# A change to a kernel

A Trainium2 kernel in raw Bass. Each change is traced through the code before it is run; then its result is given, and at the end why.

## The inputs

From the reference program:

~~~python
kernel_name = 'mk_gps_d2_gnn_r8_18c931'
~~~

The reference program's inputs, by name, type and shape:

~~~text
x: float32 [6250, 256]
src: int32 [100000]
dst: int32 [100000]
edge_weight: float32 [100000]
L0_gnn_W_l: float32 [256, 256]
L0_gnn_b_l: float32 [256]
L0_gnn_W_r: float32 [256, 256]
L0_gnn_b_r: float32 [256]
L0_gnn_att: float32 [8, 32]
L0_gnn_bias: float32 [256]
L0_mix_Wq: float32 [256, 256]
L0_mix_bq: float32 [256]
L0_mix_Wk: float32 [256, 256]
L0_mix_bk: float32 [256]
L0_mix_Wv: float32 [256, 256]
L0_mix_bv: float32 [256]
L0_mix_Wfc: float32 [256, 256]
L0_mix_bfc: float32 [256]
L0_ffn_Wg: float32 [256, 8]
L0_ffn_bg: float32 [8]
L0_ffn_W1: float32 [8, 256, 512]
L0_ffn_b1: float32 [8, 512]
L0_ffn_W2: float32 [8, 512, 256]
L0_ffn_b2: float32 [8, 256]
L1_gnn_W1: float32 [256, 64]
L1_gnn_b1: float32 [64]
L1_gnn_W2: float32 [64, 256]
L1_gnn_b2: float32 [256]
L1_mix_w_qkv: float32 [256, 768]
L1_mix_b_qkv: float32 [768]
L1_mix_kln_g: float32 [32]
L1_mix_kln_b: float32 [32]
L1_mix_vln_g: float32 [32]
L1_mix_vln_b: float32 [32]
L1_mix_w1: float32 [256, 256]
L1_mix_b1: float32 [256]
L1_mix_w2: float32 [256, 256]
L1_mix_b2: float32 [256]
L1_ffn_gate_w: float32 [256, 8]
L1_ffn_gate_b: float32 [8]
L1_ffn_w1: float32 [8, 256, 1024]
L1_ffn_b1: float32 [8, 1024]
L1_ffn_w2: float32 [8, 1024, 256]
L1_ffn_b2: float32 [8, 256]
~~~

## The kernel

This version passes the check below. Parts that the changes do not touch are left out, as marked.

~~~python
from contextlib import ExitStack
import numpy as np
import concourse.bass as bass
from concourse import mybir
ALU = mybir.AluOpType
ACT = mybir.ActivationFunctionType
AX = mybir.AxisListType
F32 = mybir.dt.float32
I32 = mybir.dt.int32
U32 = mybir.dt.uint32
P = 128
N = 6250
D = 256
E = 100000
H = 8
HC = D // H
KC = D // P
NB = (N + P - 1) // P
LAST = N - (NB - 1) * P
NP = NB * P
NT = (E + P - 1) // P
EP = NT * P
GS = 8
NG = (NT + NB - 1 + GS - 1) // GS
NG += NG % 2
# ... lines 26 to 33 stand in the diff
MASKED = -1.0e30
EPS = 1e-5
SLOPE = 0.2
MH = 64
# ... lines 38 to 48 left out
        self.eng, self.sem, self.base, self.n, self.first = eng, sem, 0, 0, 0
    def did(self, ins):
        ins.then_inc(self.sem, 1)
        self.n += 1
    def sync(self):
        self.eng.wait_ge(self.sem, self.base + self.n)
    def begin(self, per):
        self.first, self.per, self.n = self.base + self.n, per, 0
# ... lines 57 to 61 left out
def pipeline(eng, count, unroll, *stages):
    stages = [(stage + (count,))[0:3] for stage in stages]
    most = max(lag for lag, _, _ in stages)
    def emit(k):
        for lag, work, n in stages:
            if 0 <= k - lag < n:
                work(k - lag, (k - lag) % unroll, (k - lag) // unroll)
    first = -(-most // unroll) + 1
    last = min(n for _, _, n in stages) // unroll
    if last - first < 2:
        first = last = 0
    for k in range(first * unroll):
        emit(k)
    if last > first:
        with eng.Fori(first, last) as i:
            for j in range(unroll):
                for lag, work, _ in stages:
                    work(i * unroll + (j - lag), (j - lag) % unroll, i + (j - lag) // unroll)
    for k in range(last * unroll, count + most):
        emit(k)
def at_least(k, n):
    return not isinstance(k, int) or k >= n
# ... lines 84 to 89 left out
def edge_steps(nc, m, a):
    with ExitStack() as ctx:
        def sb(name, shape, dt=F32):
            return ctx.enter_context(nc.sbuf_tensor("es_" + name, shape, dt))
# ... lines 94 to 103 left out
        ones = sb("ones", [1, P])
# ... lines 105 to 114 left out
        bint = sb("bint", [P, SJ], I32)
# ... lines 116 to 122 stand in the diff
        bank = [ps(f"bank{i}") for i in range(4)]
        copied, padset = m.sem("es_copied"), m.sem("es_padset")
        padded, endsin, planned = m.sem("es_padded"), m.sem("es_endsin"), m.sem("es_planned")
        spread, spreadback, ioted = m.sem("es_spread"), m.sem("es_spreadback"), m.sem("es_ioted")
        rowsin, stored, floats = m.sem("es_rowsin"), m.sem("es_stored"), m.sem("es_floats")
        turned, turnedback, chain = m.sem("es_turned"), m.sem("es_turnedback"), m.sem("es_chain")
        identset = m.sem("es_identset")
        zeroset, zeroed = m.sem("es_zeroset"), m.sem("es_zeroed")
        ndst, ZT = NT // 2, 16
        zeros = m.big1[:, 2 * CL - ZT * D:2 * CL]
        with nc.Block() as block:
            @block.sync
            def _(sp):
# ... lines 136 to 146 left out
                sp.dma_start(ends[:, 1, :], tiles[P - 1:P, :], allow_slow_non_contiguous=True).then_inc(endsin, 16)
                sp.wait_ge(planned, 2)
                sp.dma_start(m.btab_d.rearrange("(j p) -> p j", p=P), bint[:, :], allow_slow_non_contiguous=True).then_inc(stored, 16)
                sp.wait_ge(floats, 1)
# ... lines 151 to 157 stand in the diff
                n = 0
                for buf in (m.buf0_d, m.buf1_d):
                    rows = buf.shape[0] // P
                    for lo in range(0, rows, ZT):
# ... lines 162 to 167 stand in the diff
                nc.gpsimd.memset(m.ident[:, :], 0.0).then_inc(identset, 1)
                pool.wait_ge(identset, 1)
                nc.gpsimd.affine_select(out=m.ident[:, :], in_=m.ident[:, :], compare_op=ALU.not_equal, fill=1.0,
# ... lines 171 to 184 left out
            def _(dve):
# ... lines 186 to 230 left out
                nc.vector.tensor_copy(fs[:, :, :], rs[:, :, :]).then_inc(floats, 1)
                dve.wait_ge(floats, 1)
# ... lines 233 to 239 stand in the diff
            @block.tensor
            def _(pe):
                pe.wait_ge(spread, 1)
                for i in range(4):
                    last = nc.tensor.matmul(bank[i][:, 0:ndst], ones[:, :], row[:, i // 2, (i % 2) * ndst:(i % 2 + 1) * ndst],
                                            start=True, stop=True)
# ... lines 246 to 255 stand in the diff
def blocks_of(nc, m, engine, step, n):
# ... lines 257 to 279 left out
def project_nodes(nc, m, a):
    with ExitStack() as ctx:
# ... lines 282 to 305 stand in the diff
        xt_stored, xl_stored = [s["xtst0"], s["xtst1"]], [s["xlst0"], s["xlst1"]]
        with nc.Block() as block:
            @block.sync
            def _(sp):
                sp.wait_ge(s["padz"], 1)
                for q in range(4):
                    lo, hi = q * (NB - 1) // 4, (q + 1) * (NB - 1) // 4
# ... lines 313 to 326 stand in the diff
                    sp.dma_start(m.xnt_d[k] if isinstance(k, int) else m.xnt_d[bass.ds(k, 1)].rearrange("a p d -> (a p) d"),
                                 xt[:, u, :]).then_inc(xt_stored[u], 16)
                def store_xl(k, u, r):
                    sp.wait_ge(s["xl_back"], k + 1)
# ... lines 331 to 337 left out
            def _(pool):
# ... lines 339 to 342 left out
                pool.wait_ge(s["masked"], 2)
                nc.gpsimd.affine_select(out=attm[:, :, :], in_=attm[:, :, :], compare_op=ALU.is_ge, fill=0.0, base=HC - 1,
                                        pattern=[[-P, KC], [HC, H]], channel_multiplier=-1).then_inc(s["masked"], 1)
            @block.vector
# ... lines 347 to 371 stand in the diff
                c.did(ins)
                c.sync()
                finish_stats(dve, None, 0, nc, m, st, c, s["var"], s["std"])
# ... lines 375 to 380 left out
                def evacuate(k, u, r):
# ... lines 382 to 390 stand in the diff
                        dve.wait_ge(s["kv_used"], k - 1)
                    nc.vector.tensor_tensor(kv[:, u, :], kv_ps[u][:, :], bkv[:, :], ALU.add).then_inc(s["kv_back"], 1)
# ... lines 393 to 398 left out
            def _(act):
                finish_stats(None, act, 1, nc, m, st, None, s["var"], s["std"])
                def evacuate(k, u, r):
                    act.wait_ge(s["xt_made"], k + 1)
                    if at_least(k, 2):
                        act.wait_ge(s["kv_made"], k - 1)
                        act.wait_ge(xt_stored[u], 16 * r)
                    nc.scalar.copy(xt[:, u, :], xt_ps[u][:, 0:D]).then_inc(s["xt_ready"], 1)
# ... lines 407 to 423 stand in the diff
                        pe.wait_ge(s["xt_ready"], k - 1)
                    for q in range(KC):
                        last = nc.tensor.transpose(xt_ps[u][:, q * P:(q + 1) * P], xn[:, u, q * P:(q + 1) * P], m.ident[:, :])
# ... lines 427 to 433 stand in the diff
                        if not back and at_least(k, 2):
# ... lines 435 to 439 left out
                def sum_kv(k, u, r):
                    rows = LAST if isinstance(k, int) and k == NB - 1 else P
# ... lines 442 to 448 left out
def score_edges(nc, m, a):
    with ExitStack() as ctx:
        def sb(name, shape, dt=F32):
            return ctx.enter_context(nc.sbuf_tensor("se_" + name, shape, dt))
        def ps(name, shape):
            return ctx.enter_context(nc.psum_tensor("se_" + name, shape, F32))
# ... lines 455 to 473 stand in the diff
            @block.gpsimd
            def _(pool):
                def gather(h, u, r):
# ... lines 477 to 480 left out
                    nc.gpsimd.tensor_copy(idx[:, u, :], m.src[:, bass.ds(h * HS, HS)]).then_inc(s["indexed"], 1)
                    pool.wait_ge(s["indexed"], h + 1)
                    pool.sem_inc(s["issued"], 1)
                    for k in range(HS):
                        nc.gpsimd.indirect_dma_start(half_of(u)[:, k, :], None, table,
                                                     bass.IndirectOffsetOnAxis(ap=idx[:, u, k:k + 1], axis=0)).then_inc(landed[u], 16)
# ... lines 487 to 501 stand in the diff
            def _(dve):
                def one_hot(q, v, r):
# ... lines 504 to 508 left out
                    nc.vector.tensor_tensor(oh[:, u, :, :], m.iota[:, :].unsqueeze(1).to_broadcast([P, GS, P]),
                                            m.dl[:, bass.ds(g * GS, GS)].unsqueeze(2).to_broadcast([P, GS, P]),
                                            ALU.is_equal).then_inc(s["oh_ready"], 1)
                def add(q, v, r):
# ... lines 513 to 536 stand in the diff
                    if v % 2:
                        return
                    u, g, half = v // GP, 2 * r + v // GP, (v % GP) // 2
                    act.wait_ge(s["oht_made"], 2 * g + half + 1)
# ... lines 541 to 552 stand in the diff
                    if v % 2:
                        return
                    u, g, half = v // GP, 2 * r + v // GP, (v % GP) // 2
                    pe.wait_ge(s["oh_ready"], g + 1)
# ... lines 557 to 561 left out
                def expand(q, v, r):
                    u, k = v // GP, 2 * (v % GP)
                    g = 2 * r + v // GP
                    pe.wait_ge(s["oht_ready"], 2 * g + (v % GP) // 2 + 1)
                    if at_least(q, 2):
# ... lines 567 to 609 stand in the diff
        with nc.Block() as block:
            @block.vector
# ... lines 612 to 644 stand in the diff
                        c.did(V.tensor_tensor_scan(out, run[:, 0:CL], al, initial, ALU.add, ALU.max))
# ... lines 646 to 653 left out
                    V.tensor_copy(cols[:, 0:1], out[:, CL - 1:CL] if forward else out[:, 0:1]).then_inc(s["cols"], 1)
# ... lines 655 to 677 left out
                    V.tensor_copy(v if forward else v[:, :, ::-1], hc(rows[:, 1, :])).then_inc(s["rows"], 1)
# ... lines 679 to 682 left out
                for q in range(4):
                    o = slice(q * CL // 4, (q + 1) * CL // 4)
                    V.tensor_tensor(al[:, o], al[:, o], key[:, o], ALU.subtract).then_inc(s["exps"], 1)
                for q in range(NQ4):
                    dve.wait_ge(s["unturned"], q + 1)
                    V.tensor_copy(exv[:, :, 4 * q:4 * q + 4, :].rearrange("p c j h -> p j c h"),
# ... lines 689 to 709 stand in the diff
                        last = nc.tensor.matmul(bank[0][0:1, i * P:(i + 1) * P], cols[:, i:i + 1], m.ident[:, :], start=True, stop=True)
                    last.then_inc(s["rowps"], 1)
                    pe.wait_ge(s["rows"], turn + 1)
                    nc.tensor.matmul(bank[1][:, 0:1], rows[:, 2, :], m.ones[0:1, 0:1], start=True, stop=True).then_inc(s["colps"], 1)
# ... lines 714 to 721 left out
def aggregate_edges(nc, m, a):
    with ExitStack() as ctx:
        def sb(name, shape, dt=F32):
            return ctx.enter_context(nc.sbuf_tensor("ae_" + name, shape, dt))
        v = sb("v", [P, 3, GS, AW])
        oh = sb("oh", [P, 2, GS, P])
        bank = [ctx.enter_context(nc.psum_tensor(f"ae_bank{i}", [P, 512], F32)) for i in range(8)]
        acc = m.big1[:, 0:NB * AW].rearrange("p (b d) -> p b d", d=AW)
        m.acc = acc
        acc1 = m.big0[:, 0:NB * AW].rearrange("p (b d) -> p b d", d=AW)
        s = {n: m.sem("ae_" + n) for n in "in0 in1 in2 oh_ready low_ready high_ready ex_ready summed added zeroed".split()}
        landed = [s["in0"], s["in1"], s["in2"]]
        LOW = 3
        U = 6
        def exps(g, k0, k1):
            return m.ex[:, bass.ds((g * GS + k0) * H, (k1 - k0) * H)].rearrange("p (k h) -> p k h", h=H)
# ... lines 738 to 740 left out
        with nc.Block() as block:
            @block.sync
            def _(sp):
                sp.wait_ge(s["zeroed"], 2)
                def load(g, w, r):
# ... lines 746 to 759 stand in the diff
                def scale_high(g, w, r):
                    pool.wait_ge(landed[w % 3], 32 * (2 * r + w // 3 + 1))
                    x, ex = scaled(w % 3, g, LOW, GS)
                    nc.gpsimd.tensor_tensor(x, x, ex, ALU.mult).then_inc(s["high_ready"], 1)
                pipeline(pool, NG, U, (0, scale_high))
# ... lines 765 to 771 stand in the diff
                def prepare(g, w, r):
# ... lines 773 to 778 left out
                    x, ex = scaled(w % 3, g, 0, LOW)
                    V.tensor_tensor(x, x, ex, ALU.mult).then_inc(s["low_ready"], 1)
                def add(g, w, r):
                    blocks = blocks_of(nc, m, mybir.EngineType.DVE, g * GS, GS)
# ... lines 783 to 808 left out
def of_block(t, k):
    return t[:, bass.ds(k, 1), :].rearrange("p a d -> p (a d)")
def finish_attention(nc, m, a):
    with ExitStack() as ctx:
        def sb(name, shape, dt=F32):
            return ctx.enter_context(nc.sbuf_tensor("fa_" + name, shape, dt))
# ... lines 815 to 820 left out
        rden = sb("rden", [P, NB, H])
        xs, xt = sb("xs", [P, 2, D]), sb("xt", [P, 2, D])
        xb, ga = sb("xb", [P, 2, D]), sb("ga", [P, 2, D])
        bank = [ctx.enter_context(nc.psum_tensor(f"fa_bank{i}", [P, 512], F32)) for i in range(6)]
# ... lines 825 to 827 left out
        with nc.Block() as block:
# ... lines 829 to 863 left out
            @block.vector
# ... lines 865 to 872 stand in the diff
                c.did(V.reciprocal(m.dinv[:, :], m.tmp1[:, :]))
                dve.wait_ge(s["masked"], 1 + 2 * P // HC)
# ... lines 875 to 906 left out
                def stats(k, u, r):
# ... lines 908 to 952 left out
        def sb(name, shape, dt=F32):
            return ctx.enter_context(nc.sbuf_tensor(f"r{layer}_" + name, shape, dt))
# ... lines 955 to 957 left out
        mask1, mask2, both = sb("mask1", [P, NB, NE]), sb("mask2", [P, NB, NE]), sb("both", [P, NB, NE])
# ... lines 959 to 966 left out
        bank = [ctx.enter_context(nc.psum_tensor(f"r{layer}_bank{i}", [P, 512], F32)) for i in range(6)]
# ... lines 968 to 1000 left out
                        nc.gpsimd.tensor_copy(didx[:, u, e, :], m.slots[:, e, bass.ds(g * 7, 7)]).then_inc(s["indexed"], 1)
                    pool.wait_ge(s["d_ready"], 7 * g + 7)
                    pool.sem_inc(s["issued"], 1)
                    pool.wait_ge(s["indexed"], pairs * (g + 1))
                    pool.sem_inc(s["issued"], 1)
# ... lines 1006 to 1127 left out
                def evacuate(k, u, r):
                    act.wait_ge(s["xt_made"], k + 1)
                    if at_least(k, 2):
                        act.wait_ge(s["g_made"], k - 1)
                    nc.scalar.copy(xt[:, u, :], bank[u][:, 0:D]).then_inc(s["xt_ready"], 1)
# ... lines 1133 to 1162 left out
        def sb(name, shape, dt=F32):
            return ctx.enter_context(nc.sbuf_tensor("e0_" + name, shape, dt))
# ... lines 1165 to 1171 left out
        bank = [ctx.enter_context(nc.psum_tensor(f"e0_bank{i}", [P, 512], F32)) for i in range(8)]
# ... lines 1173 to 1229 left out
                def evacuate(j, u, r):
                    act.wait_ge(s["xt_made"], j + 1)
                    if at_least(j, 2):
                        act.wait_ge(s["h_made"], j - 1)
                    nc.scalar.copy(xt[:, u, :], xt_ps[u][:, 0:D]).then_inc(s["xt_ready"], 1)
# ... lines 1235 to 1284 left out
        def sb(name, shape, dt=F32):
            return ctx.enter_context(nc.sbuf_tensor("s1_" + name, shape, dt))
        w1 = sb("w1", [P, KC, MH])
        xn, xt = sb("xn", [P, 2, D]), sb("xt", [P, 2, D])
        bank = [ctx.enter_context(nc.psum_tensor(f"s1_bank{i}", [P, 512], F32)) for i in range(4)]
# ... lines 1290 to 1321 left out
                def evacuate(k, u, r):
                    act.wait_ge(s["xt_made"], k + 1)
                    if at_least(k, 2):
                        act.wait_ge(s["h_made"], k - 1)
                        act.wait_ge(xt_stored[u], 16 * r)
                    nc.scalar.copy(xt[:, u, :], bank[u][:, 0:D]).then_inc(s["xt_ready"], 1)
# ... lines 1328 to 1350 left out
        def sb(name, shape, dt=F32):
            return ctx.enter_context(nc.sbuf_tensor(f"v{which}_" + name, shape, dt))
        NR = NG // 2
        idx, rows = sb("idx", [P, 2, GS], U32), sb("rows", [P, 2, GS, MH])
        oh = sb("oh", [P, 2, GS, P])
        xt = sb("xt", [P, D])
        bank = [ctx.enter_context(nc.psum_tensor(f"v{which}_bank{i}", [P, 512], F32)) for i in range(8)]
        s = {n: m.sem(f"v{which}_" + n) for n in "indexed issued in0 in1 oh_ready summed added zeroed xt_in weights".split()}
        landed = [s["in0"], s["in1"]]
        table = m.t_d.rearrange("b p n -> (b p) n")
        if which == 0:
            wkv, bkv = sb("wkv", [P, KC, 2, H, HC]), sb("bkv", [P, 2, H, HC])
            wmean, bmean = sb("wmean", [P, KC, 2, H]), sb("bmean", [P, 2, H])
            kvb, sq = sb("kvb", [P, 2, H, HC]), sb("sq", [P, 2, H, HC])
            var, std, rstd = sb("var", [P, 2, H]), sb("std", [P, 2, H]), sb("rstd", [P, 2, H])
# ... lines 1366 to 1381 left out
                    nc.gpsimd.tensor_copy(idx[:, u, :], m.src[:, bass.ds(g * GS, GS)]).then_inc(s["indexed"], 1)
                    pool.wait_ge(s["indexed"], g + 1)
                    pool.sem_inc(s["issued"], 1)
# ... lines 1385 to 1563 left out
        def sb(name, shape, dt=F32):
            return ctx.enter_context(nc.sbuf_tensor("fm_" + name, shape, dt))
# ... lines 1566 to 1650 left out
        def sb(name, shape, dt=F32):
            return ctx.enter_context(nc.sbuf_tensor("fc_" + name, shape, dt))
        w2, ut, us = sb("w2", [MH + 1, D]), sb("ut", [MH + 1, 2, P]), sb("us", [P, 2, MH])
        bank = [ctx.enter_context(nc.psum_tensor(f"fc_bank{i}", [P, 512], F32)) for i in range(4)]
# ... lines 1655 to 1680 left out
                def evacuate(k, u, r):
                    act.wait_ge(s["ut_made"], k + 1)
                    if at_least(k, 2):
                        act.wait_ge(s["made"], k - 1)
                    nc.scalar.copy(ut[0:MH, u, :], bank[u][0:MH, 0:P]).then_inc(s["ut_ready"], 1)
# ... lines 1686 to 1697 left out
                    nc.tensor.matmul(bank[2 + u][:, 0:D], ut[:, u, :], w2[:, :], start=True, stop=True).then_inc(s["made"], 1)
# ... lines 1699 to 1701 left out
def experts1(nc, m, a):
    with ExitStack() as ctx:
        def sb(name, shape, dt=F32):
            return ctx.enter_context(nc.sbuf_tensor("e1_" + name, shape, dt))
# ... lines 1706 to 1715 left out
        bank = [ctx.enter_context(nc.psum_tensor(f"e1_bank{i}", [P, 512], F32)) for i in range(8)]
# ... lines 1717 to 1719 left out
        with nc.Block() as block:
# ... lines 1721 to 1775 left out
            def _(pe):
                def turn(j, v, r):
# ... lines 1778 to 1808 left out
def combine_experts(nc, m, a, layer):
    with ExitStack() as ctx:
        def sb(name, shape, dt=F32):
            return ctx.enter_context(nc.sbuf_tensor(f"c{layer}_" + name, shape, dt))
# ... lines 1813 to 1820 left out
        with nc.Block() as block:
# ... lines 1822 to 1830 left out
                        nc.gpsimd.tensor_copy(idx[:, u, e, :], m.back[:, e, bass.ds(g * G, G)]).then_inc(s["indexed"], 1)
                    pool.wait_ge(s["indexed"], pairs * (g + 1))
                    pool.sem_inc(s["issued"], 1)
# ... lines 1834 to 1862 left out
                            dve.sem_inc(s["issued"], 1)
# ... lines 1864 to 1875 left out
            if layer:
                @block.sync
                def _(sp):
                    def store(g, u, r):
# ... lines 1880 to 1890 left out
def memory(nc, ctx):
    m = Chip()
    def sb(name, shape, dt=F32):
        return ctx.enter_context(nc.sbuf_tensor(name, shape, dt))
    def dram(name, shape, dt=F32):
        return nc.dram_tensor(name, shape, dt).ap()
    m.live = []
    def sem(name):
        m.live.append(nc.alloc_semaphore(name=name))
        return m.live[-1]
# ... lines 1901 to 1916 stand in the diff
    m.atta = sb("atta", [P, KC, H])
# ... lines 1918 to 1924 stand in the diff
def build(nc, a, out):
    with ExitStack() as ctx:
# ... lines 1927 to 1948 left out
# ... lines 1949 to 1955 stand in the diff
        arrays[turned] = np.ascontiguousarray(np.asarray(inputs[name]).T)
    qkv = np.asarray(inputs["L1_mix_w_qkv"]).reshape(D, H, 3 * HC)
# ... lines 1958 to 1969 left out
~~~

## The check

Each version is built for the chip and then run in the instruction-level simulator with its race detector on. The run must end, and the outputs must be finite and agree with the reference within bounds. A version can fail by a data race, a semaphore race, a deadlock, NaN or inf, wrong values, a read of memory that it has not written, or a refusal by the build. The simulator fills memory that was never written with NaN and refuses most reads of bytes that still belong to an earlier tile. The race detector takes semaphore waits and drains, with what follows from them, as order. Queue order serves between TensorE's matmuls and transposes, except in the row-tile case below; on another engine it does not order a compute instruction's write after an earlier compute instruction's read, whatever the distance. It also counts as data races, when nothing orders them, two engines on one PSUM bank and 32-partition quadrant, reads included; two matmuls from different row tiles of one tiling mode into one bank and quadrant; and two Pool instructions in which different Q7 cores both read or both write the same 16 partitions, the cores being counted from each operand's start partition. A wait on an engine's compute instruction covers its earlier compute instructions. Most reads of SBUF or PSUM bytes last written under another tensor's name are refused, padding included.

## Change 1, to the kernel above

~~~diff
--- before.py
+++ after.py
@@ -26,8 +26,8 @@
 NS = NG * GS
 SJ = (NS + P - 1) // P
 SPAD = SJ * P
-LW = D + H
-AW = D + H + 2
+SW = D + H
+AW = SW + 2
 CH = P // H
 CS = NS // CH
 CL = CS * P
@@ -116,7 +116,9 @@
         tidx = sb("tidx", [P, SJ], U32)
         rs = sb("rs", [P, SJ, P], I32)
         rd = sb("rd", [P, SJ, P], I32)
-        rw = m.big0[:, 0:SPAD].rearrange("p (j e) -> p j e", e=P)
+        part = lambda i: m.big0[:, i * SPAD:(i + 1) * SPAD].rearrange("p (j e) -> p j e", e=P)
+        rw, small, empty, lnw = part(0), part(4), part(5), part(6)
+        wset, logset, logged = m.sem("es_wset"), m.sem("es_logset"), m.sem("es_logged")
         fs = m.big0[:, SPAD:2 * SPAD].rearrange("p (j e) -> p j e", e=P)
         fd = m.big0[:, 2 * SPAD:3 * SPAD].rearrange("p (j e) -> p j e", e=P)
         fl = m.big0[:, 3 * SPAD:4 * SPAD].rearrange("p (j e) -> p j e", e=P)
@@ -151,7 +153,9 @@
                 sp.dma_start(m.key_d.rearrange("(j p) e -> p j e", p=P), fd[:, :, :]).then_inc(stored, 16)
                 sp.wait_ge(stored, 32)
                 sp.dma_start(m.btab[:, :], m.btab_d.rearrange("(a n) -> a n", a=1)).then_inc(stored, 16)
-                sp.wait_ge(stored, 48)
+                sp.wait_ge(logged, 1)
+                sp.dma_start(m.lnw_d.rearrange("(j p) e -> p j e", p=P), lnw[:, :, :]).then_inc(stored, 16)
+                sp.wait_ge(stored, 64)
             @block.scalar
             def _(act):
                 act.wait_ge(zeroset, 1)
@@ -162,6 +166,8 @@
                         hi = min(rows, lo + ZT)
                         act.dma_start(buf[lo * P:hi * P, :].rearrange("(p b) d -> p (b d)", p=P), zeros[:, 0:(hi - lo) * D]).then_inc(zeroed, 16)
                         n += 16
+                act.wait_ge(wset, 1)
+                nc.scalar.activation(lnw[:, :, :], lnw[:, :, :], ACT.Ln).then_inc(logset, 1)
                 act.wait_ge(zeroed, n)
             @block.gpsimd
             def _(pool):
@@ -233,7 +239,20 @@
                 for j in range(SJ):
                     ins = nc.vector.tensor_scalar(fl[:, j, :], fd[:, j, :], boff[:, j:j + 1], None, ALU.subtract)
                 ins.then_inc(floats, 1)
-                for q, (out, w) in enumerate(((m.src, 4), (m.src, 3), (m.dl, 4), (m.dl, 3), (m.w, 4), (m.w, 3))):
+                c.did(nc.vector.tensor_scalar(small[:, :, :], rw, 2.0 ** -60, None, ALU.is_lt))
+                c.did(nc.vector.tensor_scalar(empty[:, :, :], rw, 0.0, MASKED, ALU.is_le, ALU.mult))
+                c.sync()
+                c.did(nc.vector.tensor_scalar(lnw[:, :, :], small[:, :, :], 2.0 ** 60, 1.0, ALU.mult, ALU.add))
+                c.sync()
+                c.did(nc.vector.tensor_tensor(lnw[:, :, :], lnw[:, :, :], rw, ALU.mult))
+                c.sync()
+                nc.vector.tensor_scalar(lnw[:, :, :], lnw[:, :, :], 2.0 ** -63, None, ALU.max).then_inc(wset, 1)
+                dve.wait_ge(logset, 1)
+                c.did(nc.vector.scalar_tensor_tensor(lnw[:, :, :], small[:, :, :], -60.0 * float(np.log(2.0)), lnw[:, :, :],
+                                                     ALU.mult, ALU.add))
+                c.sync()
+                nc.vector.tensor_tensor(lnw[:, :, :], lnw[:, :, :], empty[:, :, :], ALU.add).then_inc(logged, 1)
+                for q, (out, w) in enumerate(((m.src, 4), (m.src, 3), (m.dl, 4), (m.dl, 3))):
                     dve.wait_ge(turned, q + 1)
                     o = 4 * P * (q % 2)
                     nc.vector.tensor_copy(out[:, o:o + w * P], bank[q % 4][:, 0:w * P]).then_inc(turnedback, 1)
@@ -246,10 +265,8 @@
                 last.then_inc(spreadback, 1)
                 pe.wait_ge(floats, 3)
                 pe.wait_ge(ioted, 4)
-                for q in range(6):
-                    rows = (fs, fl, rw)[q // 2]
-                    if q >= 4:
-                        pe.wait_ge(turnedback, q - 3)
+                for q in range(4):
+                    rows = (fs, fl)[q // 2]
                     for i in range(4 if q % 2 == 0 else SJ - 4):
                         last = nc.tensor.transpose(bank[q % 4][:, i * P:(i + 1) * P], rows[:, 4 * (q % 2) + i, :], m.ident[:, :])
                     last.then_inc(turned, 1)
@@ -282,24 +299,20 @@
         def sb(name, shape, dt=F32):
             return ctx.enter_context(nc.sbuf_tensor("pn_" + name, shape, dt))
         x = m.big1[:, 0:NB * D].rearrange("p (b d) -> p b d", d=D)
-        xr = m.big0[:, 0:NB * LW].rearrange("p (b d) -> p b d", d=LW)
+        xr = m.big0[:, 0:NB * D].rearrange("p (b d) -> p b d", d=D)
         m.xr = xr
         st = sb("st", [P, NB, 6])
-        wl, wr, wkv = sb("wl", [P, KC, LW]), sb("wr", [P, KC, LW]), sb("wkv", [P, KC, 2 * D])
-        wlt, wrt = sb("wlt", [P, KC, D]), sb("wrt", [P, KC, D])
-        bl, br, bkv = sb("bl", [P, LW]), sb("br", [P, LW]), sb("bkv", [P, 2 * D])
-        bcol = sb("bcol", [P, 2, KC])
-        bwide = sb("bwide", [P, 2, KC, P])
+        wl, wr, wkv = sb("wl", [P, KC, D]), sb("wr", [P, KC, D]), sb("wkv", [P, KC, 2 * D])
+        bl, br, bkv = sb("bl", [P, D]), sb("br", [P, D]), sb("bkv", [P, 2 * D])
         attc = sb("attc", [P, KC])
         attm = sb("attm", [P, KC, H])
-        attl = sb("attl", [P, KC, H])
         xn = sb("xn", [P, 2, D])
         xt = sb("xt", [P, 2, D])
-        xls = sb("xls", [P, 2, LW])
+        xls = sb("xls", [P, 2, D])
         kv = sb("kv", [P, 2, 2 * D])
         bank = [ctx.enter_context(nc.psum_tensor(f"pn_bank{i}", [P, 512], F32)) for i in range(8)]
         xt_ps, xl_ps, xr_ps, kv_ps, kvsum = bank[0:2], bank[2], bank[3], bank[4:6], bank[6:8]
-        names = ("xin padz stats zeroed weights masked attset folded foldedback var std "
+        names = ("xin padz stats zeroed weights masked var std "
                  "xn_ready xn_free xt_made xt_ready xt_bank xt_used xtst0 xtst1 xl_made xr_made kv_made xl_back xr_back "
                  "kv_back xlst0 xlst1 kv_used kv_done chain consts").split()
         s = {n: m.sem("pn_" + n) for n in names}
@@ -313,14 +326,11 @@
                     sp.dma_start(x[:, lo:hi, :], a["x"][lo * P:hi * P, :].rearrange("(b p) d -> p b d", p=P)).then_inc(s["xin"], 16)
                 sp.dma_start(x[0:LAST, NB - 1, :], a["x"][(NB - 1) * P:N, :]).then_inc(s["xin"], 16)
                 for out, w in ((wl[:, :, 0:D], "L0_gnn_W_l"), (wr[:, :, 0:D], "L0_gnn_W_r"),
-                               (wkv[:, :, 0:D], "WkT"), (wkv[:, :, D:2 * D], "WvT"), (wlt[:, :, :], "W_lT"),
-                               (wrt[:, :, :], "W_rT")):
+                               (wkv[:, :, 0:D], "WkT"), (wkv[:, :, D:2 * D], "WvT")):
                     sp.dma_start(out, a[w].rearrange("(c p) n -> p c n", p=P)).then_inc(s["weights"], 16)
                 for out, w in ((bl[:, 0:D], "L0_gnn_b_l"), (br[:, 0:D], "L0_gnn_b_r"), (bkv[:, 0:D], "L0_mix_bk"),
                                (bkv[:, D:2 * D], "L0_mix_bv")):
                     sp.dma_start(out, a[w].partition_broadcast(P)).then_inc(s["weights"], 16)
-                for out, w in ((bcol[:, 0, :], "L0_gnn_b_l"), (bcol[:, 1, :], "L0_gnn_b_r")):
-                    sp.dma_start(out, a[w].rearrange("(c p) -> p c", p=P), allow_slow_non_contiguous=True).then_inc(s["weights"], 16)
                 sp.dma_start(attc[:, :], a["L0_gnn_att"].rearrange("h c -> (h c)").rearrange("(c p) -> p c", p=P), allow_slow_non_contiguous=True).then_inc(s["weights"], 16)
                 def store_xt(k, u, r):
                     sp.wait_ge(s["xt_ready"], k + 1)
@@ -347,25 +357,11 @@
             def _(dve):
                 c = Chain(dve, s["chain"])
                 nc.vector.memset(x[:, NB - 1, :], 0.0).then_inc(s["padz"], 1)
-                dve.wait_ge(s["weights"], 16 * 13)
+                dve.wait_ge(s["weights"], 16 * 9)
                 dve.wait_ge(s["masked"], 3)
                 for q in range(KC):
-                    c.did(nc.vector.tensor_scalar(m.atta[:, q, :], attm[:, q, :], attc[:, q:q + 1], (1 - SLOPE) / 2,
-                                                  ALU.mult, ALU.mult))
-                    c.did(nc.vector.tensor_scalar(attl[:, q, :], attm[:, q, :], attc[:, q:q + 1], (1 + SLOPE) / 2,
-                                                  ALU.mult, ALU.mult))
-                    for w in range(2):
-                        c.did(nc.vector.tensor_scalar(bwide[:, w, q, :], m.iota[:, :], 0.0, bcol[:, w, q:q + 1],
-                                                      ALU.mult, ALU.add))
-                c.sync()
-                nc.vector.memset(m.ones[:, :], 1.0).then_inc(s["attset"], 1)
-                dve.wait_ge(s["folded"], 1)
-                for w, (wt, bt) in enumerate(((wl, bl), (wr, br))):
-                    for q in range(KC):
-                        c.did(nc.vector.tensor_copy(wt[:, q, D:LW], bank[w][:, H * q:H * q + H]))
-                    c.did(nc.vector.tensor_copy(bt[:, D:LW], bank[w][:, H * KC:H * KC + H]))
-                c.sync()
-                nc.vector.memset(m.tmp0[:, 0:1], 0.0).then_inc(s["foldedback"], 1)
+                    nc.vector.tensor_scalar(m.atta[:, q, :], attm[:, q, :], attc[:, q:q + 1], None, ALU.mult)
+                nc.vector.memset(m.ones[:, :], 1.0)
                 dve.wait_ge(s["xin"], 16 * 5)
                 for b in range(NB):
                     ins = nc.vector.bn_stats(st[:, b, :], x[:, b, :])
@@ -382,9 +378,9 @@
                     dve.wait_ge(s["xl_made"], k + 1)
                     if at_least(k, 2):
                         dve.wait_ge(xl_stored[u], 16 * r)
-                    nc.vector.tensor_tensor(xls[:, u, :], xl_ps[:, 0:LW], bl[:, :], ALU.add).then_inc(s["xl_back"], 1)
+                    nc.vector.tensor_tensor(xls[:, u, :], xl_ps[:, 0:D], bl[:, :], ALU.add).then_inc(s["xl_back"], 1)
                     dve.wait_ge(s["xr_made"], k + 1)
-                    nc.vector.tensor_tensor(xr[:, bass.ds(k, 1), :].rearrange("p a d -> p (a d)"), xr_ps[:, 0:LW], br[:, :],
+                    nc.vector.tensor_tensor(xr[:, bass.ds(k, 1), :].rearrange("p a d -> p (a d)"), xr_ps[:, 0:D], br[:, :],
                                             ALU.add).then_inc(s["xr_back"], 1)
                     dve.wait_ge(s["kv_made"], k + 1)
                     if at_least(k, 2):
@@ -407,17 +403,7 @@
                 pipeline(act, NB, 2, (0, evacuate))
             @block.tensor
             def _(pe):
-                pe.wait_ge(s["attset"], 1)
-                for w, wt in enumerate((wlt, wrt)):
-                    for q in range(KC):
-                        for h in range(KC):
-                            nc.tensor.matmul(bank[w][:, H * q:H * q + H], wt[:, h, q * P:(q + 1) * P], attl[:, h, :],
-                                             start=(h == 0), stop=(h == KC - 1))
-                    for h in range(KC):
-                        last = nc.tensor.matmul(bank[w][:, H * KC:H * KC + H], bwide[:, w, h, :], attl[:, h, :],
-                                                start=(h == 0), stop=(h == KC - 1))
-                last.then_inc(s["folded"], 1)
-                pe.wait_ge(s["foldedback"], 1)
+                pe.wait_ge(s["weights"], 16 * 9)
                 def turn(k, u, r):
                     pe.wait_ge(s["xn_ready"], k + 1)
                     if at_least(k, 2):
@@ -427,7 +413,7 @@
                     last.then_inc(s["xt_made"], 1)
                 def project(k, u, r):
                     pe.wait_ge(s["xt_ready"], k + 1)
-                    for out, w, n, made, back in ((xl_ps, wl, LW, "xl_made", "xl_back"), (xr_ps, wr, LW, "xr_made", "xr_back"),
+                    for out, w, n, made, back in ((xl_ps, wl, D, "xl_made", "xl_back"), (xr_ps, wr, D, "xr_made", "xr_back"),
                                                   (kv_ps[u], wkv, 2 * D, "kv_made", None)):
                         if back and at_least(k, 1):
                             pe.wait_ge(s[back], k)
@@ -455,19 +441,22 @@
         GP = GS // 2
         HS = GS // 2
         idx = sb("idx", [P, 4, HS], U32)
-        xj = sb("xj", [P, 2, GS, LW])
+        xj = sb("xj", [P, 2, GS, D])
         half_of = lambda u: xj[:, u // 2, (u % 2) * HS:(u % 2 + 1) * HS, :]
         oh = sb("oh", [P, 2, GS, P])
         oht = sb("oht", [P, 2, GS, P])
-        z = sb("z", [P, 2, GS, LW])
+        z = sb("z", [P, 2, GS, D])
         zt = sb("zt", [P, 2, 512])
+        als = sb("als", [H, 2, 4 * P])
         oht_ps = ps("oht_ps", [P, 512])
         z_ps = [ps(f"z_ps{i}", [P, 2, 512]) for i in range(2)]
         zt_ps = [ps(f"zt_ps{i}", [P, 512]) for i in range(2)]
         al_ps = ps("al_ps", [P, 512])
         s = {n: m.sem("se_" + n) for n in
-             "indexed issued xj0 xj1 xj2 xj3 st0 st1 st2 st3 oh_ready oht_made oht_ready z_made z_ready zt_made zt_ready att_made al_ready keys".split()}
+             "indexed issued xj0 xj1 xj2 xj3 st0 st1 st2 st3 oh_ready oht_made oht_ready z_made z_ready leaky_ready zt_made zt_ready att_made al_ready als0 als1 keys als_in".split()}
         landed, stored = [s[f"xj{u}"] for u in range(4)], [s[f"st{u}"] for u in range(4)]
+        al_stored = [s["als0"], s["als1"]]
+        al, lnw = m.big1[:, CL:2 * CL], m.ex
         key = m.big1[:, 0:CL]
         table = m.xl_d.rearrange("b p d -> (b p) d")
         with nc.Block() as block:
@@ -487,15 +476,25 @@
                 pipeline(pool, 2 * NG, 4, (0, gather))
             @block.sync
             def _(sp):
+                ld = m.lnw_d[0:NS, :].rearrange("(c j) e -> c (j e)", c=CH)
                 kd = m.key_d[0:NS, :].rearrange("(c j) e -> c (j e)", c=CH)
                 for c in range(CH):
                     sp.dma_start(key[c * H:(c + 1) * H, :], kd[c].partition_broadcast(H)).then_inc(s["keys"], 16)
+                    sp.dma_start(lnw[c * H:(c + 1) * H, :], ld[c].partition_broadcast(H)).then_inc(s["keys"], 16)
                 def store(h, u, r):
                     sp.wait_ge(landed[u], 16 * HS * (r + 1))
                     sp.dma_start(m.xj_d[bass.ds(h, 1)].rearrange("a p n -> (a p) n"),
                                  half_of(u).rearrange("p k d -> p (k d)")).then_inc(stored[u], 16)
-                pipeline(sp, 2 * NG, 4, (0, store))
-                sp.wait_ge(s["keys"], 16 * CH)
+                def store_scores(h, u, r):
+                    sp.wait_ge(s["al_ready"], h + 1)
+                    sp.dma_start(m.al_d[:, bass.ds(h * 4 * P, 4 * P)], als[:, u % 2, :]).then_inc(al_stored[u % 2], 16)
+                pipeline(sp, 2 * NG, 4, (0, store), (4, store_scores))
+                sp.wait_ge(s["keys"], 32 * CH)
+                for u in range(2):
+                    sp.wait_ge(al_stored[u], 16 * NG)
+                for c in range(CH):
+                    sp.dma_start(al[c * H:(c + 1) * H, :], m.al_d[:, c * CL:(c + 1) * CL]).then_inc(s["als_in"], 16)
+                sp.wait_ge(s["als_in"], 16 * CH)
                 for u in range(4):
                     sp.wait_ge(stored[u], 16 * (2 * NG // 4))
             @block.vector
@@ -513,24 +512,17 @@
                     u, k = v // GP, 2 * (v % GP)
                     if v % 2 == 0:
                         dve.wait_ge(landed[v // 2], 16 * HS * (r + 1))
-                    if v % GP == 0:
-                        if at_least(q, 2 * GP):
-                            dve.wait_ge(s["al_ready"], 2 * r + v // GP - 1)
                     dve.wait_ge(s["z_made"], q + 1)
                     if at_least(q, 2 * GP):
                         dve.wait_ge(s["zt_made"], q - (2 * GP - 1))
-                    nc.vector.tensor_tensor(z[:, u, k:k + 2, :], z_ps[v % 2][:, :, 0:LW], xj[:, u, k:k + 2, :],
+                    nc.vector.tensor_tensor(z[:, u, k:k + 2, :], z_ps[v % 2][:, :, 0:D], xj[:, u, k:k + 2, :],
                                             ALU.add).then_inc(s["z_ready"], 1)
-                def scores(q, v, r):
-                    if v % GP != GP - 1:
-                        return
-                    u, g = v // GP, 2 * r + v // GP
-                    dve.wait_ge(s["att_made"], q + 1)
+                def leaky(q, v, r):
+                    u, k = v // GP, 2 * (v % GP)
                     dve.wait_ge(s["z_ready"], q + 1)
-                    nc.vector.tensor_tensor(m.ex[:, bass.ds(g * GS * H, GS * H)].rearrange("p (k h) -> p k h", h=H),
-                                            al_ps[:, 0:GS * H].rearrange("p (k h) -> p k h", h=H), z[:, u, :, D:LW],
-                                            ALU.add).then_inc(s["al_ready"], 1)
-                pipeline(dve, NS // 2, 2 * GP, (7, scores), (0, one_hot), (3, add))
+                    zq = z[:, u, k:k + 2, :]
+                    nc.vector.scalar_tensor_tensor(zq, zq, SLOPE, zq, ALU.mult, ALU.max).then_inc(s["leaky_ready"], 1)
+                pipeline(dve, NS // 2, 2 * GP, (0, one_hot), (4, leaky), (3, add))
             @block.scalar
             def _(act):
                 def one_hot_turned(q, v, r):
@@ -541,12 +533,20 @@
                     if at_least(q, 2 * GP):
                         act.wait_ge(s["z_made"], GP * (g - 1))
                     nc.scalar.copy(oht[:, u, 4 * half:4 * half + 4, :].rearrange("p k n -> p (k n)"), oht_ps[:, :]).then_inc(s["oht_ready"], 1)
-                def absolute(q, v, r):
+                def evacuate(q, v, r):
                     act.wait_ge(s["zt_made"], q + 1)
                     if at_least(q, 2):
                         act.wait_ge(s["att_made"], q - 1)
-                    nc.scalar.activation(zt[:, v % 2, :], zt_ps[v % 2][:, :], ACT.Abs).then_inc(s["zt_ready"], 1)
-                pipeline(act, NS // 2, 2 * GP, (0, one_hot_turned), (5, absolute))
+                    nc.scalar.copy(zt[:, v % 2, :], zt_ps[v % 2][:, :]).then_inc(s["zt_ready"], 1)
+                def scores(q, v, r):
+                    if v % 2 == 0:
+                        return
+                    h, w = 4 * r + v // 2, v // 2
+                    act.wait_ge(s["att_made"], q + 1)
+                    if at_least(q, 4):
+                        act.wait_ge(al_stored[w % 2], 16 * (2 * r + w // 2))
+                    nc.scalar.copy(als[:, w % 2, :], al_ps[0:H, :]).then_inc(s["al_ready"], 1)
+                pipeline(act, NS // 2, 2 * GP, (0, one_hot_turned), (6, evacuate), (8, scores))
             @block.tensor
             def _(pe):
                 def turn_one_hot(q, v, r):
@@ -567,43 +567,39 @@
                         pe.wait_ge(s["z_ready"], q - 1)
                     blocks = blocks_of(nc, m, mybir.EngineType.PE, q * 2, 2)
                     for i in range(2):
-                        last = nc.tensor.matmul(z_ps[v % 2][:, i, 0:LW], oht[:, u, k + i, :], of_block(m.xr, blocks[i]),
+                        last = nc.tensor.matmul(z_ps[v % 2][:, i, 0:D], oht[:, u, k + i, :], of_block(m.xr, blocks[i]),
                                                 start=True, stop=True)
                     last.then_inc(s["z_made"], 1)
                 def turn(q, v, r):
                     u, k = v // GP, 2 * (v % GP)
-                    pe.wait_ge(s["z_ready"], q + 1)
+                    pe.wait_ge(s["leaky_ready"], q + 1)
                     if at_least(q, 2):
                         pe.wait_ge(s["zt_ready"], q - 1)
                     for i in range(2):
                         for c in range(KC):
-                            last = nc.tensor.transpose(zt_ps[v % 2][:, i * D + c * P:i * D + (c + 1) * P],
+                            last = nc.tensor.transpose(zt_ps[v % 2][:, (2 * c + i) * P:(2 * c + i + 1) * P],
                                                        z[:, u, k + i, c * P:(c + 1) * P], m.ident[:, :])
                     last.then_inc(s["zt_made"], 1)
                 def attend(q, v, r):
-                    k, g = 2 * (v % GP), 2 * r + v // GP
                     pe.wait_ge(s["zt_ready"], q + 1)
-                    if v % GP == 0 and at_least(q, GP):
-                        pe.wait_ge(s["al_ready"], g)
-                    for i in range(2):
-                        for c in range(KC):
-                            last = nc.tensor.matmul(al_ps[:, (k + i) * H:(k + i + 1) * H],
-                                                    zt[:, v % 2, i * D + c * P:i * D + (c + 1) * P], m.atta[:, c, :],
-                                                    start=(c == 0), stop=(c == KC - 1))
+                    if v % 2 == 0 and at_least(q, 2):
+                        pe.wait_ge(s["al_ready"], 4 * r + v // 2)
+                    for c in range(KC):
+                        last = nc.tensor.matmul(al_ps[0:H, (v % 2) * 2 * P:(v % 2 + 1) * 2 * P], m.atta[:, c, :],
+                                                zt[:, v % 2, 2 * c * P:2 * (c + 1) * P], start=(c == 0), stop=(c == KC - 1))
                     last.then_inc(s["att_made"], 1)
-                pipeline(pe, NS // 2, 2 * GP, (0, turn_one_hot), (2, expand), (4, turn), (6, attend))
+                pipeline(pe, NS // 2, 2 * GP, (0, turn_one_hot), (2, expand), (5, turn), (7, attend))
 def normalise_edges(nc, m, a):
     with ExitStack() as ctx:
         def sb(name, shape, dt=F32):
             return ctx.enter_context(nc.sbuf_tensor("ne_" + name, shape, dt))
-        small, lnw, empty = sb("small", [P, NS]), sb("lnw", [P, NS]), sb("empty", [P, NS])
         cols = sb("cols", [P, 4])
         cki, carry = sb("cki", [P, 1]), sb("carry", [P, 2])
         rows = sb("rows", [1, 6, P])
         bank = [ctx.enter_context(nc.psum_tensor(f"ne_bank{i}", [P, 512], F32)) for i in range(4)]
-        s = {n: m.sem("ne_" + n) for n in "w ln logw turned back cols rowps rows colps exps exped unturned done chain".split()}
-        key, run = m.big1[:, 0:CL], m.big1[:, CL:2 * CL + 1]
-        al, top = m.big0[:, 0:CL], m.big0[:, CL:2 * CL]
+        s = {n: m.sem("ne_" + n) for n in "cols rowps rows colps exps exped unturned done chain".split()}
+        key, al = m.big1[:, 0:CL], m.big1[:, CL:2 * CL]
+        run, top = m.big0[:, 0:CL + 1], m.big0[:, CL + 1:2 * CL + 1]
         exv = m.ex[:, :].rearrange("p (c j h) -> p c j h", c=CH, h=H)
         NQ4 = CS // 4
         assert CS % 4 == 0
@@ -612,33 +608,12 @@
             def _(dve):
                 c = Chain(dve, s["chain"])
                 V = nc.vector
-                w = m.w[:, 0:NS]
-                c.did(V.tensor_scalar(small[:, :], w, 2.0 ** -60, None, ALU.is_lt))
-                c.did(V.tensor_scalar(empty[:, :], w, 0.0, MASKED, ALU.is_le, ALU.mult))
-                c.sync()
-                c.did(V.tensor_scalar(lnw[:, :], small[:, :], 2.0 ** 60, 1.0, ALU.mult, ALU.add))
-                c.sync()
-                c.did(V.tensor_tensor(lnw[:, :], lnw[:, :], w, ALU.mult))
-                c.sync()
-                V.tensor_scalar(lnw[:, :], lnw[:, :], 2.0 ** -63, None, ALU.max).then_inc(s["w"], 1)
                 c.did(V.memset(run[:, 0:1], 0.0))
                 c.did(V.memset(run[:, CL:CL + 1], 0.0))
                 c.did(V.tensor_tensor(run[:, 1:CL], key[:, 1:CL], key[:, 0:CL - 1], ALU.is_equal))
+                c.did(V.tensor_tensor(al, al, m.ex[:, :], ALU.add))
                 c.sync()
                 c.did(V.tensor_scalar(run[:, 1:CL], run[:, 1:CL], -1.0, -MASKED, ALU.add, ALU.mult))
-                dve.wait_ge(s["ln"], 1)
-                c.did(V.scalar_tensor_tensor(lnw[:, :], small[:, :], -60.0 * float(np.log(2.0)), lnw[:, :], ALU.mult, ALU.add))
-                c.sync()
-                c.did(V.tensor_tensor(lnw[:, :], lnw[:, :], empty[:, :], ALU.add))
-                c.sync()
-                V.tensor_tensor(top.rearrange("p (j c h) -> p c j h", c=CH, h=H), exv,
-                                lnw[:, :].rearrange("p (c j) -> p c j", c=CH).unsqueeze(3).to_broadcast([P, CH, CS, H]),
-                                ALU.add).then_inc(s["logw"], 1)
-                for q in range(NQ4):
-                    dve.wait_ge(s["turned"], q + 1)
-                    V.tensor_copy(al[:, q * 512:(q + 1) * 512], bank[q % 4][:, :]).then_inc(s["back"], 1)
-                dve.wait_ge(s["back"], NQ4)
-                dve.wait_ge(s["turned"], NQ4)
                 c.sync()
                 def scan(out, forward, initial):
                     if forward:
@@ -689,21 +664,12 @@
                                   bank[q % 4][:, :].rearrange("p (j c h) -> p j c h", j=4, h=H)).then_inc(s["done"], 1)
             @block.scalar
             def _(act):
-                act.wait_ge(s["w"], 1)
-                nc.scalar.activation(lnw[:, :], lnw[:, :], ACT.Ln).then_inc(s["ln"], 1)
                 for q in range(4):
                     act.wait_ge(s["exps"], q + 1)
                     o = slice(q * CL // 4, (q + 1) * CL // 4)
                     nc.scalar.activation(al[:, o], al[:, o], ACT.Exp).then_inc(s["exped"], 1)
             @block.tensor
             def _(pe):
-                pe.wait_ge(s["logw"], 1)
-                for q in range(NQ4):
-                    if q >= 4:
-                        pe.wait_ge(s["back"], q - 3)
-                    for i in range(4):
-                        last = nc.tensor.transpose(bank[q % 4][:, i * P:(i + 1) * P], top[:, (4 * q + i) * P:(4 * q + i + 1) * P], m.ident[:, :])
-                    last.then_inc(s["turned"], 1)
                 for turn in range(2):
                     pe.wait_ge(s["cols"], turn + 1)
                     for i in range(3):
@@ -746,14 +712,14 @@
                     if at_least(g, 3):
                         sp.wait_ge(s["summed"], GS * (g - 2))
                     for i in range(2):
-                        sp.dma_start(v[:, w % 3, i * GS // 2:(i + 1) * GS // 2, 0:LW],
-                                     m.xj_d[bass.ds(2 * g + i, 1)].rearrange("a p (k d) -> (a p) k d", d=LW)).then_inc(landed[w % 3], 16)
+                        sp.dma_start(v[:, w % 3, i * GS // 2:(i + 1) * GS // 2, 0:D],
+                                     m.xj_d[bass.ds(2 * g + i, 1)].rearrange("a p (k d) -> (a p) k d", d=D)).then_inc(landed[w % 3], 16)
                 pipeline(sp, NG, U, (0, load))
             @block.scalar
             def _(act):
                 def weights(g, w, r):
                     act.wait_ge(landed[w % 3], 32 * (2 * r + w // 3 + 1))
-                    nc.scalar.copy(v[:, w % 3, :, D:LW], exps(g, 0, GS)).then_inc(s["ex_ready"], 1)
+                    nc.scalar.copy(v[:, w % 3, :, D:SW], exps(g, 0, GS)).then_inc(s["ex_ready"], 1)
                 pipeline(act, NG, U, (0, weights))
             @block.gpsimd
             def _(pool):
@@ -765,7 +731,7 @@
             @block.vector
             def _(dve):
                 V = nc.vector
-                V.memset(v[:, :, :, LW:AW], 1.0).then_inc(s["zeroed"], 1)
+                V.memset(v[:, :, :, SW:AW], 1.0).then_inc(s["zeroed"], 1)
                 V.memset(acc[:, :, :], 0.0).then_inc(s["zeroed"], 1)
                 V.memset(acc1[:, :, :], 0.0).then_inc(s["zeroed"], 1)
                 dve.wait_ge(s["zeroed"], 3)
@@ -865,8 +831,8 @@
             def _(dve):
                 c = Chain(dve, s["chain"])
                 V = nc.vector
-                V.tensor_scalar(m.tmp0[:, :], m.acc[:, :, LW], 1.0, None, ALU.add).then_inc(s["sqrt_in"], 1)
-                c.did(V.tensor_scalar(rden[:, :, :], m.acc[:, :, D:LW], 1e-16, None, ALU.add))
+                V.tensor_scalar(m.tmp0[:, :], m.acc[:, :, SW], 1.0, None, ALU.add).then_inc(s["sqrt_in"], 1)
+                c.did(V.tensor_scalar(rden[:, :, :], m.acc[:, :, D:SW], 1e-16, None, ALU.add))
                 c.sync()
                 c.did(V.reciprocal(rden[:, :, :], rden[:, :, :]))
                 dve.wait_ge(s["sqrt"], 1)
@@ -1901,16 +1867,16 @@
     m.sem = sem
     m.src_p, m.dst_p, m.w_p = dram("src_p", [EP], I32), dram("dst_p", [EP], I32), dram("w_p", [EP])
     m.btab_d, m.key_d = dram("btab_d", [SPAD], I32), dram("key_d", [SPAD, P])
-    m.xnt_d, m.xl_d = dram("xnt_d", [NB, P, D]), dram("xl_d", [NB, P, LW])
+    m.xnt_d, m.xl_d = dram("xnt_d", [NB, P, D]), dram("xl_d", [NB, P, D])
     m.ident, m.iota, m.ones = sb("ident", [P, P]), sb("iota", [P, P]), sb("ones", [P, P])
     m.btab = sb("btab", [1, SPAD], I32)
     m.src, m.dl = sb("src_steps", [P, SPAD], U32), sb("dl_steps", [P, SPAD])
-    m.w = sb("w_steps", [P, SPAD])
+    m.lnw_d, m.al_d = dram("lnw_d", [SPAD, P]), dram("al_d", [H, NS * P])
     m.buf0_d, m.y0_d = dram("buf0_d", [T0 * P, D]), dram("y0_d", [T0 * P, D])
     m.buf1_d, m.y1_d = dram("buf1_d", [NE * CT * P, D]), dram("y1_d", [NE * CT * P, D])
     m.dinv, m.prob, m.st, m.e8 = sb("dinv", [P, NB]), sb("prob", [P, NB]), sb("st", [P, NB, 6]), sb("e8", [P, NE])
     m.slots, m.back, m.etab = sb("slots", [P, 2, NB], U32), sb("back", [P, 2, NB], U32), sb("etab", [1, T0], I32)
-    m.xj_d = dram("xj_d", [2 * NG, P, GS // 2 * LW])
+    m.xj_d = dram("xj_d", [2 * NG, P, GS // 2 * D])
     m.ex = sb("ex", [P, NS * H])
     m.mean, m.rstd = sb("mean", [P, NB]), sb("rstd", [P, NB])
     m.tmp0, m.tmp1 = sb("tmp0", [P, NB]), sb("tmp1", [P, NB])
@@ -1918,7 +1884,7 @@
     m.kvt, m.bd = sb("kvt", [P, KC, P]), sb("bd", [P, KC, P])
     m.t_d = dram("t_d", [NB, P, MH])
     m.m2, m.c2 = sb("m2", [P, KC, D]), sb("c2", [P, KC])
-    m.big0, m.big1 = sb("big0", [P, 2 * CL]), sb("big1", [P, 2 * CL + 8])
+    m.big0, m.big1 = sb("big0", [P, 2 * CL + 8]), sb("big1", [P, 2 * CL + 8])
     m.table = m.big0[:, 0:NB * MH].rearrange("p (b n) -> p b n", n=MH)
     m.agg = m.big0[:, NB * MH:2 * NB * MH].rearrange("p (b n) -> p b n", n=MH)
     return m
@@ -1949,7 +1915,7 @@
         experts1(nc, m, a)
         end_stage(nc, m)
         combine_experts(nc, m, a, 1)
-TURNED = {"L0_gnn_W_l": "W_lT", "L0_gnn_W_r": "W_rT", "L0_mix_Wk": "WkT", "L0_mix_Wv": "WvT", "L0_mix_Wfc": "WfcT"}
+TURNED = {"L0_mix_Wk": "WkT", "L0_mix_Wv": "WvT", "L0_mix_Wfc": "WfcT"}
 def laid_out(inputs):
     arrays = {n: np.ascontiguousarray(v) for n, v in inputs.items() if n not in ("L0_mix_Wk", "L0_mix_Wv", "L0_mix_Wfc")}
     for name, turned in TURNED.items():
~~~

### Trace

1. Hunks in order.
- Constants: `LW` goes, `SW = D + H` = 264 and `AW = SW + 2` = 266.
- edge_steps: `part(i)` views of `m.big0`; new `small`, `empty`, `lnw`; semaphores `wset`, `logset`, `logged`; SP stores `lnw_d`; ACT takes Ln; DVE gains seven instructions; PE transposes four groups instead of six.
- project_nodes: width D, folding removed, weights count 9, `m.atta` unscaled.
- score_edges: new `als`, `leaky_ready`, `als0`, `als1`, `als_in`; `lnw` loads into `m.ex`; stages `leaky`, `evacuate`, `scores`, `store_scores`; `al_ps` is now [H, 512]; lags change.
- normalise_edges: log work and forward turn removed; `al` in `big1`, `run` and `top` in `big0`.
- aggregate_edges, finish_attention: `LW` becomes `SW`, xj width D.
- memory: `m.w` goes, `lnw_d` and `al_d` come, `big0` grows by 8. `TURNED` shrinks.

2. Numbers. NB=49, LAST=106, NT=782, NG=837//8=104 (even), NS=832, SJ=7, SPAD=896, CH=16, CS=52, CL=6656. `big0` has 13320 columns. `part(6)` ends at 6272, `xr` at 12544, `top` at 2*CL+1=13313, `acc1` at 49*266=13034. All fit. Named SBUF loses 3584 B of `m.w` and 1024 B of `xj`/`z`, and gains 4096 B of `als` and 32 B of `big0`, so the scoring stage does not grow.

3. edge_steps, DVE. Is `rw` landed when DVE reads it? The row-load waits are left out. The old PE code transposed `rw` behind only `floats` 3 and `ioted` 4, so its arrival had to be covered by what those carry. `floats` is DVE's own stream, with three visible or implied increments, while `ioted` is Pool's; the exact placement cannot be read, though a wait by DVE before its first row copy is the natural one. This remains a small doubt.
`small` and `empty` are followed by `c.sync()`; the multiply-add, then a sync; the product, then a sync; the max increments `wset`. ACT waits `wset` 1, writes Ln in place and increments `logset`; DVE waits for it, adds -60 ln2, syncs, adds `empty` and increments `logged`. Every read-after-write has a wait; the Trainium skill's VectorE page says that its drain does not make such reads safe.

4. SP there: key and table stores reach 32, `btab` 48, `lnw_d` 64, and the only later wait is 64. Two DMAs share `stored` while in flight, but the wait is for their full sum, so it cannot pass early. ACT's zero DMAs are issued before its `wset` wait, and DVE needs none of them: no cycle.

5. PE there: q=0..3 uses banks 0..3 once each, so the `turnedback` wait has nothing left to guard. DVE copies `m.src` from q 0,1 and `m.dl` from q 2,3, columns 0:512 and 512:896. Ln now covers steps 832..895 as well; the old transposes read those rows already, and the max keeps Ln's argument positive.

6. project_nodes. DMAs on `weights`: 4 matrices, 4 biases, `attc` = 9, matching `16 * 9` on both DVE and PE. `masked` 3 precedes `m.atta`. `atta` and `m.ones` have no increment of their own; the `c.did(ins)` on the last bn_stats is later on DVE, and `atta` is first read in the next stage. `folded`, `foldedback` and `attset` have no printed user left. Banks 0 and 1 serve only the turns now.

7. Scores layout. Transposes write column (2c+i)*128; `attend` reads 2c*128 to 2(c+1)*128, which is both steps for chunk c. `lhsT` is [128,8], the moving operand [128,256], output partitions 0:8, half v%2. The start flag on the second half clears bits only, and the first half is already finished, so its data stays. Columns are step*128+e; four steps per store give h=q//2, 208 stores, `al_d` width 106496. Block c reads c*6656, the same order as `key_d` and `lnw_d` under "(c j) e". The result is att · max(0.2z, z), equal to the old abs form.

8. `al_ps` reuse. attend(2) waits `al_ready` ≥ 1, set by scores(1); attend(8) has r=1, v=0 and waits 4; attend(414) has r=51, v=6 and waits 207. Each is q/2, after the ACT read of the same bank. ACT waits `att_made` ≥ q+1 at odd q, and PE writes the bank next only at even q. No conflict.

9. `als` reuse. scores at q=5 is h=2, w=2, waits als0 ≥ 16; q=9 is h=4, r=1, w=0, waits 32; q=415 is h=207, waits als1 ≥ 16*103. One DMA per slot is in flight, so partial counts cannot mix. Final waits are 16*104 each, and `keys` totals 32*16=512. `als_in` needs 256 from 16 loads.

10. `z` reuse. add(8) waits `zt_made` ≥ 1, turn(0), which itself waited `leaky_ready` 1. Is dropping DVE's `al_ready` wait safe? Its only purpose was `z[..., D:LW]`, now gone. leaky(q) waits `z_ready` q+1 and reads and writes identical elements. turn waits `leaky_ready`, so it never sees raw z. `zt` is guarded by `att_made` ≥ q-1 and `zt_ps` by `zt_ready` ≥ q-1.

11. Deadlock. At trip t: DVE leaky(t-4), add(t-3); PE expand(t-2), turn(t-5), attend(t-7); ACT evacuate(t-6), scores(t-8). turn(q) at q+5 needs leaky at DVE q+4. evacuate(q) at q+6 needs turn at PE q+5. attend(q), q even, at PE q+7 needs scores(q-1), also ACT q+7; that ACT trip is odd, so one_hot_turned returns, and evacuate(q+1) needs turn(q+1) and attend(q-1), both PE q+6. No loop.
SP: store(k) needs gather k, which needs adds up to about 2k-7; those require attends only to about 2k-13 and scores near k-8, whose slots were stored by store_scores(k-10), already issued. It flows.

12. normalise_edges. `m.ex` holds ln w over all 128 partitions (16*8) and is waited through `keys`. `al + m.ex` is in the chain, with syncs before the scan and before the later `exv` writes. `run[:,0]`, `run[:,CL]` and `run[:,1:CL]` are all written. `top` was formerly filled by the log sum; its remaining uses are in left-out lines, where a scan output is the evident role. PE's first bank use now follows `cols`.

13. aggregate_edges: v columns 0:256 are loaded, 256:264 copied from ex, 264:266 set to one; `m.acc[:, :, SW]` is the count and D:SW the denominators. The xj row is 4*256 on both sides.

14. Weighing. No printed fault is found. Riskiest is the in-place `leaky` between add and turn, closed by `pe.wait_ge(s["leaky_ready"], q + 1)`; next is the one-bank `al_ps`, closed by the `al_ready` wait. Residual doubt lies in the unseen row-load wait and unseen uses of `top`. A pass is expected.

Verdict before the run: it passes the check (chance of passing: 86 in 100).

### Result

The version passed the check.

## Why change 1 passed

A near version was refused by the build:

~~~text
AssertionError: scalar_tensor_tensor: in0 and in1 cannot both be in PSUM; an instruction reads at most one non-scalar input from PSUM (copy one to SBUF first)
  line 526, in _: pipeline(dve, NS // 2, 2 * GP, (0, one_hot), (3, add), (5, leaky))
  line 74, in pipeline: emit(k)
  line 68, in emit: work(k - lag, (k - lag) % unroll, (k - lag) // unroll)
  line 524, in leaky: nc.vector.scalar_tensor_tensor(zt[:, v % 2, :], zt_ps[v % 2][:, :], SLOPE, zt_ps[v % 2][:, :],
~~~

From that version to this one:

~~~diff
--- before.py
+++ after.py
@@ -454,5 +454,5 @@
         al_ps = ps("al_ps", [P, 512])
         s = {n: m.sem("se_" + n) for n in
-             "indexed issued xj0 xj1 xj2 xj3 st0 st1 st2 st3 oh_ready oht_made oht_ready z_made z_ready zt_made zt_ready att_made al_ready als0 als1 keys als_in".split()}
+             "indexed issued xj0 xj1 xj2 xj3 st0 st1 st2 st3 oh_ready oht_made oht_ready z_made z_ready leaky_ready zt_made zt_ready att_made al_ready als0 als1 keys als_in".split()}
         landed, stored = [s[f"xj{u}"] for u in range(4)], [s[f"st{u}"] for u in range(4)]
         al_stored = [s["als0"], s["als1"]]
@@ -519,10 +519,9 @@
                                             ALU.add).then_inc(s["z_ready"], 1)
                 def leaky(q, v, r):
-                    dve.wait_ge(s["zt_made"], q + 1)
-                    if at_least(q, 2):
-                        dve.wait_ge(s["att_made"], q - 1)
-                    nc.vector.scalar_tensor_tensor(zt[:, v % 2, :], zt_ps[v % 2][:, :], SLOPE, zt_ps[v % 2][:, :],
-                                                   ALU.mult, ALU.max).then_inc(s["zt_ready"], 1)
-                pipeline(dve, NS // 2, 2 * GP, (0, one_hot), (3, add), (5, leaky))
+                    u, k = v // GP, 2 * (v % GP)
+                    dve.wait_ge(s["z_ready"], q + 1)
+                    zq = z[:, u, k:k + 2, :]
+                    nc.vector.scalar_tensor_tensor(zq, zq, SLOPE, zq, ALU.mult, ALU.max).then_inc(s["leaky_ready"], 1)
+                pipeline(dve, NS // 2, 2 * GP, (0, one_hot), (4, leaky), (3, add))
             @block.scalar
             def _(act):
@@ -535,4 +534,9 @@
                         act.wait_ge(s["z_made"], GP * (g - 1))
                     nc.scalar.copy(oht[:, u, 4 * half:4 * half + 4, :].rearrange("p k n -> p (k n)"), oht_ps[:, :]).then_inc(s["oht_ready"], 1)
+                def evacuate(q, v, r):
+                    act.wait_ge(s["zt_made"], q + 1)
+                    if at_least(q, 2):
+                        act.wait_ge(s["att_made"], q - 1)
+                    nc.scalar.copy(zt[:, v % 2, :], zt_ps[v % 2][:, :]).then_inc(s["zt_ready"], 1)
                 def scores(q, v, r):
                     if v % 2 == 0:
@@ -543,5 +547,5 @@
                         act.wait_ge(al_stored[w % 2], 16 * (2 * r + w // 2))
                     nc.scalar.copy(als[:, w % 2, :], al_ps[0:H, :]).then_inc(s["al_ready"], 1)
-                pipeline(act, NS // 2, 2 * GP, (0, one_hot_turned), (7, scores))
+                pipeline(act, NS // 2, 2 * GP, (0, one_hot_turned), (6, evacuate), (8, scores))
             @block.tensor
             def _(pe):
@@ -569,5 +573,5 @@
                 def turn(q, v, r):
                     u, k = v // GP, 2 * (v % GP)
-                    pe.wait_ge(s["z_ready"], q + 1)
+                    pe.wait_ge(s["leaky_ready"], q + 1)
                     if at_least(q, 2):
                         pe.wait_ge(s["zt_ready"], q - 1)
@@ -585,5 +589,5 @@
                                                 zt[:, v % 2, 2 * c * P:2 * (c + 1) * P], start=(c == 0), stop=(c == KC - 1))
                     last.then_inc(s["att_made"], 1)
-                pipeline(pe, NS // 2, 2 * GP, (0, turn_one_hot), (2, expand), (4, turn), (6, attend))
+                pipeline(pe, NS // 2, 2 * GP, (0, turn_one_hot), (2, expand), (5, turn), (7, attend))
 def normalise_edges(nc, m, a):
     with ExitStack() as ctx:
~~~

The easiest place to break is where the leaky rectifier takes its operands. max(0.2z, z) in one instruction reads z twice, and the scores need it transposed, which puts z in PSUM. The near version did it there: `scalar_tensor_tensor(zt[:, v % 2, :], zt_ps[v % 2][:, :], SLOPE, zt_ps[v % 2][:, :],`. The build refused it because in0 and in1 "cannot both be in PSUM". The rule comes from the message. The Trainium skill's PSUM page agrees and adds that trn2 reads a second PSUM tensor as zeros without an error; that version was not run on a chip.

Here `nc.vector.scalar_tensor_tensor(zq, zq, SLOPE, zq, ALU.mult, ALU.max)` runs before the transpose, on `zq = z[:, u, k:k + 2, :]`. That is SBUF for both inputs and the output, with identical elements and one start partition. Turning only moves elements, so the values are the same.

The new place needs two orders. `dve.wait_ge(s["z_ready"], q + 1)` puts the sum before the rectifier. `pe.wait_ge(s["leaky_ready"], q + 1)` keeps the transpose off raw z. PSUM is then emptied by `nc.scalar.copy(zt[:, v % 2, :], zt_ps[v % 2][:, :])`, a single PSUM input, whose `zt_ready` guards the bank and whose `att_made` wait guards `zt`. The PE lags 5 and 7 and the ACT lags 6 and 8 leave no cycle among the waits: each waits on work of an earlier trip, except that `attend` at even q waits on `scores(q - 1)` of the same trip, which itself needs only earlier PE trips and SP's earlier store of its `als` slot.

The trace in hindsight. Step 10 decided it: it closed the in-place rectifier by `z_ready` and `leaky_ready`. It never checked which memory the two inputs lie in, the very point on which the near version was refused.

Step 3 is false in "behind only `floats` 3 and `ioted` 4". The removed loop made the `rw` groups, q = 4 and 5, wait for `turnedback` 1 and 2 as well, and PE had already waited for `spread` 1. Its inference about when `rw` had landed rests on left-out lines; the pass settles that doubt for the simulator.

Step 1 is false in "`al_ps` is now [H, 512]": the tensor is still `ps("al_ps", [P, 512])`, and only its rows `0:H` are now used.

Step 11's gather bounds and step 12's filling of `top` also rested on left-out lines, and the pass settles both there.

To carry over. When an elementwise step that reads one tensor as both inputs is placed around a transpose, check which memory each input lies in: VectorE takes at most one tensor input from PSUM. If it runs in SBUF before the transpose, check that the transpose waits on its semaphore and not on the earlier sum's.
